# A change to a kernel

A Trainium2 kernel in raw Bass. Each change is traced through the code before it is run; then its result is given, and at the end why.

## The inputs

The reference program's inputs, by name, type and shape:

~~~text
L0_attn_x: float32 [8, 256, 128]
L0_attn_wq_sem: float32 [128, 64]
L0_attn_wk_sem: float32 [128, 64]
L0_attn_wq_geo: float32 [128, 64]
L0_attn_wk_geo: float32 [128, 64]
L0_attn_wv: float32 [128, 128]
L0_attn_wo: float32 [128, 128]
L0_attn_k_sem_null: float32 [64]
L0_attn_k_geo_null: float32 [64]
L0_attn_v_null: float32 [128]
L0_ffn_attn_norm_w: float32 [128]
L0_ffn_ffn_norm_w: float32 [128]
L0_ffn_qkv_w: float32 [128, 1536]
L0_ffn_qkv_b: float32 [1536]
L0_ffn_proj_w: float32 [1024, 128]
L0_ffn_proj_b: float32 [128]
L0_ffn_attn_sink: float32 [16]
L0_ffn_gate_w: float32 [128, 32]
L0_ffn_gate_b: float32 [32]
L0_ffn_W_up: float32 [32, 128, 256]
L0_ffn_W_down: float32 [32, 128, 128]
~~~

## The kernel

This version passes the check below. Parts that the changes do not touch are left out, as marked.

~~~python
import math
from contextlib import ExitStack
import numpy as np
import concourse.bass as bass
from concourse import mybir
ACT = mybir.ActivationFunctionType
ALU = mybir.AluOpType
AX = mybir.AxisListType
F32 = mybir.dt.float32
F32R = mybir.dt.float32r
BF16 = mybir.dt.bfloat16
U32 = mybir.dt.uint32
BATCH, T, D = 8, 256, 128
P = 128
TILES = BATCH * T // P
TOKENS = BATCH * T
H = 16
G = 4
KV, DH = 4, 64
QB = H * DH // P
KB = KV * DH // P
HD = 4
VD = 8
E, TOPK, DFF = 32, 4, 128
# ... lines 25 to 29 left out
CHUNKS = TOKENS // 512
W_QK, W_SWAP = 0, (QB + KB) * P
W_V = 2 * (QB + KB) * P
W_PROJ = W_V + KV * DH
W_GATE = W_PROJ + QB * D
W_END = W_GATE + E
M_Q, M_QS, M_K, M_KS, M_V, M_O, M_END = (P * i for i in range(7))
C_B, C_BS, C_W1, C_W2, C_NULL, C_END = 0, QB + KB, 2 * (QB + KB), 2 * (QB + KB) + 1, 2 * (QB + KB) + 2, 2 * (QB + KB) + 3
R_BV = 0
R_PB = R_BV + KV * DH
R_SINK = R_PB + D
R_GB = R_SINK + H
R_VN = R_GB + E
R_END = R_VN + P
T_FFN, T_MID = 0, 4 * T
T_ID = 8 * T
# ... lines 46 to 52 stand in the diff
    def rotary(angle, scale, signs):
        return [f32(scale) * np.cos(angle), f32(scale) * np.sin(angle) * signs]
    inv = (f32(1.0) / f32(150000.0) ** (np.arange(0, DH, 2, dtype=f32) / f32(DH))).astype(f32)
    angle = ((pos / f32(32.0))[None, :] * inv[:, None]).astype(f32)
    dim = np.arange(P) % DH
    angle = angle[dim // 2]
    sign = np.where(dim % 2 == 0, -1.0, 1.0).astype(f32)[:, None]
    ffn = rotary(angle, DH ** -0.5, sign) + rotary(angle, 1.0, sign)
    inv = (f32(1.0) / f32(10000.0) ** (np.arange(0, HD, 2, dtype=f32) / f32(HD))).astype(f32)
    angle = (pos[None, :] * inv[:, None]).astype(f32)
    dim = np.arange(P // 2) % HD
    angle = np.concatenate([np.zeros((P // 2, T), f32), angle[dim % (HD // 2)]])
    sign = np.concatenate([np.ones(P // 2), np.where(dim < HD // 2, -1.0, 1.0)]).astype(f32)[:, None]
    mid = rotary(angle, HD ** -0.5, sign) + rotary(angle, 1.0, sign)
    head = (np.arange(P)[:, None] % (P // 2) // HD == np.arange(H)[None, :]).astype(f32)
    iota = np.tile(np.arange(E, dtype=f32), (P, 1))
    table = np.concatenate(ffn + mid + [np.eye(P, dtype=f32), head, iota], axis=1)
# ... lines 70 to 77 stand in the diff
        self.sems, self.past = sems, past
    def __getitem__(self, name):
        return self.sems[name]
    def at(self, name, value):
# ... lines 82 to 88 stand in the diff
    base_ready=(1, 0), x1_ready=(2, 2), square_ready=(2, 0), rms_step=(4, 0), h2_ready=(2, 0), h2T_ready=(2, 0),
    h2_split=(4, 0), gate_step=(10, 0), combine_step=(10, 0), top_shift=(2, 0), top_exp=(2, 0), )
PRIMED = ("combine_step", "exp_done", "pT_ready", "pT1_ready", "yraw_ready", "scores_full", "x1_ready", "h2_split")
EXPERT_SIGNALS = dict(
    combine_out=16, w_loaded0=8 * E, w_loaded1=8 * E, d_loaded0=8 * E, d_loaded1=8 * E, d_high=E, d_low=E, h_high=CHUNKS * E, h_low=CHUNKS * E, cb_loaded0=8 * E,
    cb_loaded1=8 * E, w_high=E, w_low=E, ug_full=CHUNKS * E,
    sg_ready=CHUNKS * E, hu_ready=CHUNKS * E, h_ready=CHUNKS * E, down_done=CHUNKS * E, y2T_ready0=2, y2T_ready1=2,
    turn_full=CHUNKS, turned=CHUNKS, cT_full=CHUNKS, cT_ready=CHUNKS)
class Use:
    def __init__(self, n, before):
        self.n, self.before, self.bank = n, before, n % 2
    def number(self, k):
        return self.n + self.before * k if self.before else self.n
    def turn(self, k):
        return self.n // 2 + self.before // 2 * k if self.before else self.n // 2
class Frame:
    def __init__(self, now, steps, weigh):
        self.now, self.steps, self.weigh = now, steps, weigh
    def unit(self, lag):
        for dk, s in self.now:
            if lag <= s < UNITS + lag:
                return dk, s - lag
        return None
class Layer:
    def __init__(self, ffn, signals):
        self.ffn, self.signals = ffn, signals
        self.ropes = QB + KB if ffn else 2
        self.width = DH if ffn else VD
        self.values = KV * DH if ffn else P
        self.lag = lag = 1 if ffn else 2
        self.turns = 2 if ffn else 1
        self.blocks = ["k0", "q0", "q1", "k1"] + [f"q{n}" for n in range(2, QB)] if ffn else ["k0", "q0"]
# ... lines 121 to 124 left out
        at = [4, 5, 5, 6, 6, 6, 7, 8, 9, 9, 10, 10, 10] if ffn else [5, 6, 6, 6, 7, 7, 7]
        self.slots = UNITS + 9 + lag
        steps = [[] for _ in range(self.slots)]
        for lt in range(4):
# ... lines 129 to 166 left out
def build(nc, x, table, masks, ffn_w, mid_w, columns, rows, w_up, w_down, out):
    combine_dram = [nc.dram_tensor(f"combine_{n}", (E, TOKENS), F32).ap() for n in range(2)]
    with ExitStack() as ctx:
        def sb(name, shape, dt=F32):
            return ctx.enter_context(nc.sbuf_tensor(name, shape, dt))
        def sem(name):
            return ctx.enter_context(nc.semaphore(name))
        ps = ctx.enter_context(nc.psum_tensor("ps", [P, 8, 512], F32))
        BANK_PT, BANK_MISC = 4, 6
        BANK_U, BANK_G, BANK_ACC = 0, 2, 4
        xr = sb("xr", [P, TILES * D])
        tb = sb("tb", [P, T_END])
        mk = sb("mk", [P, B_END], BF16)
        wf = sb("wf", [P, W_END])
        wm = sb("wm", [P, M_END])
        col = sb("col", [P, C_END])
        row = sb("row", [P, R_END])
# ... lines 184 to 199 left out
        rot_a = sb("rot_a", [P, 2, T])
# ... lines 201 to 246 left out
        down = sb("down", [P, 2, D])
        dnh = sb("dnh", [P, 2, D], F32R)
        dnl = sb("dnl", [P, 2, D], F32R)
        sg = yraw[:, 0, :].rearrange("p (n t) -> p n t", n=2)
        cb = shared[:, 0:2 * TOKENS].rearrange("p (s t) -> p s t", s=2)
        hu = shared[:, 2 * TOKENS:3 * TOKENS].rearrange("p (n t) -> p n t", n=4)
        he = shared[:, 3 * TOKENS:4 * TOKENS].rearrange("p (n t) -> p n t", n=4)
        cT = shared[0:E, 3 * TOKENS:4 * TOKENS]
# ... lines 255 to 261 stand in the diff
        mid_sems = {s: sem(f"mid_{s}") for s, n in ATTENTION_SIGNALS.items() if n[1]}
        ffn_sems = {s: sem(f"ffn_{s}") for s, n in ATTENTION_SIGNALS.items() if n[0]}
        expert_sems = {s: sem(f"expert_{s}") for s in EXPERT_SIGNALS}
        layers = [Layer(True, Signals(ffn_sems, {s: int(s in PRIMED) for s in ffn_sems})),
                  Layer(False, Signals(mid_sems, {s: int(s in PRIMED) for s in mid_sems})),
# ... lines 267 to 273 stand in the diff
            eng.drain().then_inc(phase_done, 1)
            eng.wait_ge(phase_done, ENGINES * (n + 1))
        def program(eng, attention, experts):
            attention(layers[0])
            phase(eng, 0)
            experts(0)
            phase(eng, 1)
            attention(layers[1])
            phase(eng, 2)
            attention(layers[2])
            phase(eng, 3)
            experts(1)
        def rounds(eng, body):
            body(0, "start")
            with eng.Fori(0, ROUNDS - 1) as k:
                body(k, "loop")
            body(ROUNDS - 1, "end")
        def take(k, steps, front_step, tail_step):
            for dk, (ahead, kind, arg), use in steps:
                kk = k + dk if dk else k
                bank = ps[:, BANK_MISC + use.bank, :]
                if ahead:
                    front_step(2 * kk + ahead, ahead % 2, bank, use.number(k), use.turn(k), use.bank, kind, arg)
# ... lines 297 to 301 left out
        def at_slot(frame, k, slots):
            for dk, s in frame.now:
                for n, slot in enumerate(slots):
                    if s == slot:
                        yield (k + dk if dk else k), n
# ... lines 307 to 313 left out
        def queries_by(L, i):
            return sum(name[0] == "q" for name in L.blocks[:i + 1])
        def later(b):
            return not (isinstance(b, int) and b == 0)
        def keys(lt):
            return P * (lt % 2 + 1)
        def score_view(n, lt):
            if lt % 2 == 0:
                return ps[:, 2 * (n % 2), :].rearrange("p (h k) -> p h k", h=4)
            return ps[:, 2 * (n % 2):2 * (n % 2) + 2, :].rearrange("p b (h k) -> p (b h) k", h=2)
# ... lines 324 to 337 stand in the diff
            def load_down(S, e, s):
                sp.dma_start(down[:, s, :], w_down[bass.ds(e, 1), :, :].rearrange("e f d -> f (e d)"))\
                    .then_inc(S[f"d_loaded{s}"], 16)
            def attention(L):
                if L.ffn:
                    for e in range(2):
                        load_up(moe[layers.index(L) // 2], e, e)
                        load_down(moe[layers.index(L) // 2], e, e)
            def experts(number):
                S = moe[number]
                dram = combine_dram[number]
                sp.wait_ge(*S.at("cT_ready", CHUNKS))
                sp.dma_start(dram, cT[:, :]).then_inc(S["combine_out"], 16)
                sp.wait_ge(*S.at("combine_out", 16))
                def load_weight(e, s):
                    sp.dma_start(cb[:, s, :], dram[bass.ds(e, 1), :].broadcast_to([P, TOKENS]))\
                        .then_inc(S[f"cb_loaded{s}"], 16)
                def load(e, s):
                    sp.wait_ge(*S.at("w_low", e - 1))
                    sp.wait_ge(*S.at("combine_out", 16))
                    load_up(S, e, s)
                    sp.wait_ge(*S.at("h_ready", CHUNKS * (e - 1)))
                    sp.wait_ge(*S.at("combine_out", 16))
                    load_weight(e, s)
                    sp.wait_ge(*S.at("d_low", e - 1))
                    sp.wait_ge(*S.at("combine_out", 16))
                    load_down(S, e, s)
                load_weight(0, 0)
                load_weight(1, 1)
                with sp.Fori(1, E // 2) as kk:
                    for s in range(2):
                        load(kk * 2 + s, s)
            program(sp, attention, experts)
            sp.wait_ge(*moe[1].at("turned", CHUNKS))
            sp.dma_start(out.rearrange("b (t p) d -> p (b t) d", p=P),
                         xr[:, :].rearrange("p (c d) -> p c d", d=D)).then_inc(stored, 16)
# ... lines 374 to 380 stand in the diff
                def front_step(b, par, misc, use, turn, bank, kind, i):
                    pe.wait_ge(*S.at(f"misc_free{bank}", turn))
                    if kind == "turn_x":
                        pe.wait_ge(*S.at("normed", 2 * b + 2))
                        for t in range(2):
                            last = pe.transpose(misc[:, t * P:(t + 1) * P], (hh if L.ffn else xn)[:, t, :], ident)
                    elif kind == "rope":
                        pe.wait_ge(*S.at("xT_ready", b + 1))
                        if L.ffn:
                            blk = block_of(L, i)
                            pair = wf[:, W_QK + blk * P:], wf[:, W_SWAP + blk * P:]
                        else:
                            pair = ((wm[:, M_K:], wm[:, M_KS:]), (wm[:, M_Q:], wm[:, M_QS:]))[i]
# ... lines 394 to 399 stand in the diff
                        pe.wait_ge(*S.at("q_ready", b + 1))
                        last = pe.matmul(misc[:, 0:H], qT[:, par, 0, i * P:(i + 1) * P], null_q[:, :],
                                         start=True, stop=True)
                    last.then_inc(S["misc_full"], 1)
                def tail_step(k, misc, use, turn, bank, kind, arg):
                    lt = arg[0] if kind == "turn_y" else arg
                    tile = 4 * k + lt
                    pe.wait_ge(*S.at(f"misc_free{bank}", turn))
                    if kind == "turn_y":
                        pe.wait_ge(*S.at("yn_ready", tile + 1))
                        blocks = 4 if L.ffn else 1
                        for n in range(blocks):
                            c = (arg[1] * blocks + n) * P
                            last = pe.transpose(misc[:, n * P:(n + 1) * P], yn[:, c:c + P], ident)
                    elif kind == "project":
                        pe.wait_ge(*S.at("yT_ready", L.turns * (tile + 1)))
                        blocks = QB if L.ffn else 1
                        for n in range(blocks):
                            w = wf[:, W_PROJ + n * D:W_PROJ + (n + 1) * D] if L.ffn else wm[:, M_O:M_O + D]
                            last = pe.matmul(misc[:, 0:D], yT[:, n * P:(n + 1) * P], w,
                                             start=(n == 0), stop=(n == blocks - 1))
                    elif kind == "turn_h":
                        pe.wait_ge(*S.at("h2_ready", tile + 1))
                        last = pe.transpose(misc[:, 0:P], h2[:, :], ident)
                    elif kind == "gate":
                        pe.wait_ge(*S.at("h2T_ready", tile + 1))
                        last = pe.matmul(misc[:, 0:E], h2T[:, :], wf[:, W_GATE:W_GATE + E], start=True, stop=True)
                    last.then_inc(S["misc_full"], 1)
                def scores(k, s, half):
# ... lines 429 to 437 left out
                    elif L.ffn:
                        pe.wait_ge(*S.at("q_ready", QB * b + 2 * g + 2))
                        pe.wait_ge(*S.at("k_ready", KB * b + g // 2 + 1))
                    else:
                        pe.wait_ge(*S.at("q_ready", b + 1))
                        pe.wait_ge(*S.at("k_ready", G * b + g + 1))
                    bank = 2 * (s % 2)
# ... lines 445 to 448 left out
                    heads = kpad[:, j, g, :, 0:keys(lt)] if L.ffn else \
                        kz[:, j, 4 * g + 2 * n:4 * g + 2 * n + 2, 0:keys(lt)]
                    if lt % 2 == 0:
                        if n == 0:
                            pe.matmul(ps[:, bank, :], mk[:, B_ID:B_ID + P], mk[:, B_M0:B_M0 + 512],
# ... lines 454 to 465 stand in the diff
                    lt = s // 4
                    pe.wait_ge(*S.at("exp_done", UNITS * k + s + 1))
                    pe.wait_ge(*S.at("pT_ready", UNITS * k + s))
                    if lt > 0:
                        pe.wait_ge(*S.at("pT1_ready", UNITS // 2 * k + 4 * (lt // 2) + (s % 4 if lt % 2 else 0)))
                    for c in range(keys(lt) // P):
                        for h in range(4):
                            last = pe.transpose(ps[:, BANK_PT + c, h * P:(h + 1) * P],
                                                prob[:, s % 4, h, c * P:(c + 1) * P], ident)
                    last.then_inc(S["pT_full"], 1)
                def weigh(k, s, y, turn, bank):
                    pe.wait_ge(*S.at(f"misc_free{bank}", turn))
# ... lines 478 to 483 left out
                    for h in range(4):
                        for c in range(keys(lt) // P):
                            at = g * DH if L.ffn else (4 * g + h) * VD
                            last = pe.matmul(y[:, h * w:(h + 1) * w], pT[:, s % 2, c, h * P:(h + 1) * P],
                                             v[:, j, c, at:at + w], start=(c == 0), stop=(c == lt % 2))
                    last.then_inc(S["misc_full"], 1)
                first_front(L, front_step)
                def body(k, part):
                    for frame in L.plan[part]:
                        if frame.unit(0):
                            dk, s = frame.unit(0)
# ... lines 495 to 498 left out
                        if frame.unit(L.lag + 1):
                            dk, s = frame.unit(L.lag + 1)
                            use = frame.weigh
                            weigh(k + dk if dk else k, s, ps[:, BANK_MISC + use.bank, :], use.turn(k), use.bank)
                        if frame.unit(L.lag):
                            dk, s = frame.unit(L.lag)
# ... lines 505 to 507 left out
            def experts(number):
# ... lines 509 to 517 left out
                def ups(kk, j, wait):
# ... lines 519 to 524 left out
                    for n, bank in enumerate((BANK_U, BANK_G)):
                        f = slice(n * DFF, (n + 1) * DFF)
                        to = ps[:, bank + two, :]
                        pe.matmul(to, uph[:, s, f], h2h[:, xs], start=True, stop=False)
                        pe.matmul(to, uph[:, s, f], h2l[:, xs], start=False, stop=False)
                        last = pe.matmul(to, upl[:, s, f], h2h[:, xs], start=False, stop=True)
                    last.then_inc(S["ug_full"], 1)
                def downs(kk, j, final):
# ... lines 533 to 536 left out
                    to = ps[:, BANK_ACC + c, :]
# ... lines 538 to 541 left out
                pe.wait_ge(*S.at("cT_ready", CHUNKS))
# ... lines 543 to 553 left out
                for n in range(TILES):
                    pe.wait_ge(*S.at(f"y2T_ready{n // 4 % 2}", n // 8 + 1))
                    last = pe.transpose(ps[:, n // 4, n % 4 * P:(n % 4 + 1) * P], y2T[:, n * P:(n + 1) * P], ident)
                    if n % 4 == 3:
                        last.then_inc(S["turn_full"], 1)
            program(pe, attention, experts)
        @block.vector
        def _(dve):
            for sems in (ffn_sems, mid_sems):
                for name in PRIMED:
                    if name in sems:
# ... lines 565 to 571 stand in the diff
            dve.memset(minus_one[:, :], -1.0)
            dve.memset(minus_half[:, :], -0.5).then_inc(prep, 1)
            dve.wait_ge(prep, 6)
            def attention(L):
                S = L.signals
                def statistics(b):
                    for t in range(2):
                        xt = xr[:, bass.ds(b * T + t * P, P)]
                        dve.bn_stats(stat[:, t, :], xt).then_inc(S["stats"], 1)
                def moments(b):
# ... lines 582 to 584 left out
                    dve.tensor_scalar(powers[:, 0, :], mv[:, :, 1], EPS, None, ALU.add).then_inc(S["pow_ready"], 1)
# ... lines 586 to 588 left out
                def norm(b):
# ... lines 590 to 594 left out
                    for t in range(2):
                        xt = xr[:, bass.ds(b * T + t * P, P)]
                        dve.tensor_scalar(xn[:, t, :], xt, mv[:, t, 0:1], rstd[:, 0, t:t + 1], ALU.subtract,
                                          ALU.mult).then_inc(S["xn_ready" if L.ffn else "normed"], 1)
                    if L.ffn:
                        for t in range(2):
                            xt = xr[:, bass.ds(b * T + t * P, P)]
                            dve.tensor_scalar(hh[:, t, :], xt, mv[:, t, 0:1], rstd[:, 1, t:t + 1], ALU.subtract,
                                              ALU.mult).then_inc(S["normed"], 1)
                def front_step(b, par, misc, use, turn, bank, kind, i):
                    if kind == "rope":
                        if L.ffn:
# ... lines 607 to 614 stand in the diff
                        is_key = L.blocks[i][0] == "k"
                        t0 = (T_FFN if L.ffn else T_MID) + (2 * T if is_key else 0)
                        for n, to in enumerate((rot_a, rot_b)):
                            src, angle = misc[:, n * T:(n + 1) * T], tb[:, t0 + n * T:t0 + (n + 1) * T]
                            if L.ffn:
# ... lines 620 to 632 stand in the diff
                                src = slice(64 * half, 64 * half + 64)
                                for place in range(2):
                                    dst = slice(64 * place, 64 * place + 64)
                                    last = dve.tensor_tensor(kpad[dst, par, 2 * kb + half, place, :],
                                                             rot_a[src, i % 2, :], rot_b[src, i % 2, :], ALU.add)
                            last.then_inc(S["k_ready"], 1)
                    elif kind == "value":
                        dve.wait_ge(*S.at("misc_full", use + 1))
                        if later(b):
                            dve.wait_ge(*S.at("yraw_ready", 8 * (b - 1)))
                        if L.ffn:
                            dve.tensor_tensor(v[:, par, i, :], misc[:, 0:KV * DH], row[:, R_BV:R_BV + KV * DH],
                                              ALU.add).then_inc(S["v_ready"], 1)
# ... lines 646 to 648 left out
                        dve.sem_inc(S[f"misc_free{bank}"], 1)
                    elif kind == "null":
                        dve.wait_ge(*S.at("misc_full", use + 1))
# ... lines 652 to 654 left out
                        dve.sem_inc(S[f"misc_free{bank}"], 1)
# ... lines 656 to 680 left out
                def tail_step(k, misc, use, turn, bank, kind, arg):
# ... lines 682 to 697 left out
                    elif kind == "gate":
# ... lines 699 to 703 left out
                        dve.sem_inc(S[f"misc_free{bank}"], 1)
                        dve.max(out=top8[:, :], in_=gl[:, :]).then_inc(S["gate_step"], 1)
                        dve.wait_ge(*S.at("gate_step", G0 + 2))
                        dve.tensor_scalar(ntop[:, :], top8[:, 0:1], -1.0, None, ALU.mult).then_inc(S["top_shift"], 1)
# ... lines 708 to 721 left out
                    dve.wait_ge(*S.at("h2_split", 2 * tile + 1))
                    dve.tensor_tensor(low, h2T[:, :], high.bitcast(F32), ALU.subtract).then_inc(S["h2_split"], 1)
                statistics(0)
                dve.wait_ge(*S.at("stats", 2))
# ... lines 726 to 731 stand in the diff
                        if frame.unit(0):
                            dk, s = frame.unit(0)
                            row_max(k + dk if dk else k, s)
                        for b, par in ahead_at(frame, k, part, 2 + L.lag):
                            moments(b)
                        if frame.unit(L.lag):
                            dk, s = frame.unit(L.lag)
# ... lines 739 to 753 left out
            def experts(number):
# ... lines 755 to 798 left out
                for c in (0, 2):
                    dve.wait_ge(*S.at("down_done", CHUNKS * (E - 1) + c + 1))
                    dve.tensor_copy(y2T[:, 512 * c:512 * c + 512], ps[:, BANK_ACC + c, :]).then_inc(S["y2T_ready0"], 1)
                for c in range(CHUNKS):
                    xt = xr[:, 512 * c:512 * c + 512]
                    dve.wait_ge(*S.at("turn_full", c + 1))
                    dve.scalar_tensor_tensor(xt, ps[:, c, :], 0.5, xt, ALU.mult, ALU.add).then_inc(S["turned"], 1)
# ... lines 806 to 812 stand in the diff
                def release(copied, value, bank):
                    act.wait_ge(*S.at(copied, value))
                    act.sem_inc(S[f"misc_free{bank}"], 1)
                def front_step(b, par, misc, use, turn, bank, kind, i):
                    if kind == "turn_x":
                        act.wait_ge(*S.at("misc_full", use + 1))
# ... lines 819 to 821 left out
                        else:
                            act.activation(xT[:, :], misc[:, 0:T], ACT.Copy).then_inc(S["xT_ready"], 1)
                        release("xT_ready", b + 1, bank)
                def exps(k, s):
                    lt, g = s // 4, s % 4
                    act.wait_ge(*S.at("shift_ready", UNITS * k + s + 1))
                    for h in range(4):
                        one = 4 * g + h
                        last = act.activation(prob[:, s % 4, h, 0:keys(lt)], score_view(s, lt)[:, h, :], ACT.Exp,
                                              bias=shift[:, lt % 2, one:one + 1],
                                              accum_out=total[:, lt % 2, one:one + 1])
                    last.then_inc(S["exp_done"], 1)
# ... lines 834 to 836 left out
                def copy_pT1(k, s):
                    act.wait_ge(*S.at("pT_full", UNITS * k + s + 1))
                    act.activation(pT[:, s % 2, 1, :], ps[:, BANK_PT + 1, :], ACT.Copy).then_inc(S["pT1_ready"], 1)
# ... lines 840 to 846 left out
                def tail_step(k, misc, use, turn, bank, kind, arg):
                    lt = arg[0] if kind == "turn_y" else arg
                    tile = 4 * k + lt
                    if kind == "turn_y":
                        n = 4 * P if L.ffn else P
                        act.wait_ge(*S.at("misc_full", use + 1))
# ... lines 853 to 859 left out
                    elif kind == "turn_h":
                        act.wait_ge(*S.at("misc_full", use + 1))
# ... lines 862 to 865 left out
                    elif kind == "gate":
                        act.wait_ge(*S.at("top_shift", tile + 1))
                        act.activation(etop[:, :], top8[:, 0:TOPK], ACT.Exp, bias=ntop[:, :], accum_out=esum[:, :])\
                            .then_inc(S["top_exp"], 1)
                first_front(L, front_step)
                def body(k, part):
                    for frame in L.plan[part]:
                        take(k, frame.steps[0:1], front_step, tail_step)
                        if frame.unit(L.lag + 1):
# ... lines 875 to 881 stand in the diff
                            dk, s = frame.unit(0)
# ... lines 883 to 888 stand in the diff
                S = moe[number]
                def silu(kk, j):
                    act.wait_ge(*S.at("ug_full", 8 * kk + j + 1))
                    act.activation(sg[:, j % 2, :], ps[:, BANK_G + j % 2, :], ACT.Silu).then_inc(S["sg_ready"], 1)
                for c in range(CHUNKS):
                    act.wait_ge(*S.at("cT_full", c + 1))
                    act.activation(cT[:, 512 * c:512 * c + 512], ps[0:E, c, :], ACT.Copy).then_inc(S["cT_ready"], 1)
                def high_part(kk, j):
                    act.wait_ge(*S.at("h_ready", 8 * kk + j + 1))
                    act.activation(heh[:, j % 4, :], he[:, j % 4, :], ACT.Copy).then_inc(S["h_high"], 1)
                silu(0, 0)
                def body(kk, last):
                    for j in range(8):
                        if not (last and j == 7):
                            silu(kk, j + 1)
                        high_part(kk, j)
                with act.Fori(0, E // 2 - 1) as kk:
                    body(kk, False)
                body(E // 2 - 1, True)
                for c in (1, 3):
                    act.wait_ge(*S.at("down_done", CHUNKS * (E - 1) + c + 1))
                    act.activation(y2T[:, 512 * c:512 * c + 512], ps[:, BANK_ACC + c, :], ACT.Copy)\
                        .then_inc(S["y2T_ready1"], 1)
# ... lines 912 to 930 stand in the diff
                            pool.tensor_tensor(kT[:, :], rot_a[:, 0, :], rot_b[:, 0, :], ALU.add)\
                                .then_inc(S["kT_ready"], 1)
                        else:
                            pool.tensor_tensor(qT[:, par, 0, :], rot_a[:, 1, :], rot_b[:, 1, :], ALU.add)\
                                .then_inc(S["q_ready"], 1)
                def residual_base(b, par):
# ... lines 937 to 939 left out
                    for t in range(2):
                        last = pool.tensor_tensor(base[:, par, t, :], xn[:, t, :], row[:, R_PB:R_PB + D], ALU.add)
                    last.then_inc(S["base_ready"], 1)
                def spread_keys(b, par, g):
                    pool.wait_ge(*S.at("kT_ready", b + 1))
                    shape = [P, 4, T]
                    pool.tensor_tensor(
                        kz[:, par, 4 * g:4 * g + 4, :], kT[:, :].unsqueeze(1).broadcast_to(shape),
                        head_mask[:, 4 * g:4 * g + 4].unsqueeze(2).broadcast_to(shape), ALU.mult)\
                        .then_inc(S["k_ready"], 1)
# ... lines 950 to 959 left out
                def rms_norm(k, lt):
                    tile = 4 * k + lt
                    pool.wait_ge(*S.at("square_ready", tile + 1))
                    pool.tensor_tensor(msq_eps[:, :], msq[:, :], eps[:, :], ALU.add).then_inc(S["rms_step"], 1)
                    pool.wait_ge(*S.at("rms_step", 2 * tile + 1))
                    pool.tensor_tensor(rms[:, :], msq_eps[:, :], minus_half[:, 0:1], ALU.pow)\
                        .then_inc(S["rms_step"], 1)
                    pool.wait_ge(*S.at("rms_step", 2 * tile + 2))
                    pool.tensor_tensor(h2[:, :], x1[:, :], rms[:, 0:1].broadcast_to([P, D]), ALU.mult).then_inc(S["h2_ready"], 1)
# ... lines 969 to 988 left out
                def normalise(k, lt):
                    tile = 4 * k + lt
                    w = L.width
                    shape = [P, H, w]
                    y = yraw[:, lt % 2, 0:H * w].rearrange("p (h w) -> p h w", h=H)
                    pool.wait_ge(*S.at("rinv_ready", tile + 1))
                    pool.wait_ge(*S.at("yraw_ready", UNITS * k + 4 * lt + 4))
                    if not L.ffn:
                        nv = nully[:, :].rearrange("p (h w) -> p h w", h=H)
                        vn = row[:, R_VN:R_VN + P].rearrange("p (h w) -> p h w", h=H)
                        pool.tensor_tensor(nv, vn, sexp[:, lt % 2, :].unsqueeze(2).broadcast_to(shape), ALU.mult)\
                            .then_inc(S["null_step"], 1)
                        pool.wait_ge(*S.at("null_step", 2 * tile + 1))
                        pool.tensor_tensor(y, y, nv, ALU.add).then_inc(S["null_step"], 1)
                        pool.wait_ge(*S.at("null_step", 2 * tile + 2))
                    pool.tensor_tensor(yn[:, 0:H * w].rearrange("p (h w) -> p h w", h=H), y,
                                       rinv[:, lt % 2, :].unsqueeze(2).broadcast_to(shape), ALU.mult)\
                        .then_inc(S["yn_ready"], 1)
# ... lines 1007 to 1009 left out
                first_front(L, front_step)
                if not L.ffn:
                    for g in range(G):
                        spread_keys(0, 0, g)
                def body(k, part):
# ... lines 1015 to 1023 stand in the diff
                            for b, par in ahead_at(frame, k, part, 6):
                                residual_base(b, par)
                        take(k, frame.steps, front_step, tail_step)
# ... lines 1027 to 1032 stand in the diff
                                    spread_keys(b, par, g)
                rounds(pool, body)
            def experts(number):
                S = moe[number]
                def scale(kk, j):
                    e, s, c = kk * 2 + j // 4, j // 4, j % 4
                    if c == 0:
                        pool.wait_ge(*S.at(f"cb_loaded{s}", (kk + 1) * 16))
                    pool.wait_ge(*S.at("hu_ready", 8 * kk + j + 1))
                    pool.tensor_tensor(he[:, j % 4, :], hu[:, j % 4, :], cb[:, s, 512 * c:512 * c + 512], ALU.mult)\
                        .then_inc(S["h_ready"], 1)
                with pool.Fori(0, E // 2) as kk:
                    for j in range(8):
                        scale(kk, j)
            program(pool, attention, experts)
def kernel(**inputs):
# ... lines 1049 to 1056 left out
    qkv, bias = a["ffn_qkv_w"], a["ffn_qkv_b"]
    nqk = (QB + KB) * P
    proj = a["ffn_proj_w"].reshape(QB, P, D).transpose(1, 0, 2).reshape(P, QB * D)
    ffn_w = np.concatenate([qkv[:, :nqk], partners(qkv[:, :nqk], 2, False), qkv[:, nqk:], proj, a["ffn_gate_w"]], axis=1)
# ... lines 1061 to 1063 left out
    mid_w = np.concatenate([joint("q", False), joint("q", True), joint("k", False), joint("k", True),
                            a["attn_wv"], a["attn_wo"]], axis=1)
    null = np.concatenate([a["attn_k_sem_null"], a["attn_k_geo_null"]])[:, None]
    columns = np.concatenate([bias[:nqk].reshape(-1, P).T, partners(bias[:nqk], 2, False).reshape(-1, P).T,
                              a["ffn_attn_norm_w"][:, None], a["ffn_ffn_norm_w"][:, None], null], axis=1)
    rows = np.concatenate([bias[nqk:], a["ffn_proj_b"], a["ffn_attn_sink"], a["ffn_gate_b"], a["attn_v_null"]])[None, :]
    table, masks = shape_constants()
# ... lines 1071 to 1082 left out
~~~

## The check

Each version is built for the chip and then run in the instruction-level simulator with its race detector on. The run must end, and the outputs must be finite and agree with the reference within bounds. A version can fail by a data race, a semaphore race, a deadlock, NaN or inf, wrong values, a read of memory that it has not written, or a refusal by the build. The simulator fills memory that was never written with NaN and refuses most reads of bytes that still belong to an earlier tile.

## Change 1, to the kernel above

~~~diff
--- before.py
+++ after.py
@@ -46,7 +46,7 @@
 T_HEAD = T_ID + P
 T_IOTA = T_HEAD + H
 T_END = T_IOTA + E
-B_ID, B_M0, B_M1F, B_M1M, B_END = 0, P, P + 512, P + 1024, P + 1536
+B_ID, B_M0, B_M1, B_END = 0, P, P + 512, P + 1024
 def shape_constants():
     f32 = np.float32
     pos = np.arange(T, dtype=f32)
@@ -70,8 +70,7 @@
     query, key = np.arange(P)[:, None], np.arange(P)[None, :]
     future = np.where(key > query, MASKED, 0.0)
     stale = np.where(P + query - key > WINDOW, MASKED, 0.0)
-    none = np.zeros((P, P))
-    masks = [np.eye(P)] + [future] * 4 + [stale, future] * 2 + [none, future] * 2
+    masks = [np.eye(P)] + [future] * 4 + [stale, future] * 2
     return np.ascontiguousarray(table, dtype=f32), np.concatenate(masks, axis=1).astype(np.dtype("bfloat16"))
 class Signals:
     def __init__(self, sems, past):
@@ -82,7 +81,7 @@
         return self.sems[name], value + self.past[name]
 ATTENTION_SIGNALS = dict(
     stats=(2, 2), moments=(2, 2), pow_ready=(2, 1), rstd=(1, 1), xn_ready=(2, 0), normed=(2, 2), xT_ready=(1, 1),
-    misc_full=(31, 19), misc_free0=(15.5, 9.5), misc_free1=(15.5, 9.5), ab_ready=(20, 4), q_ready=(8, 1), kT_ready=(0, 1), k_ready=(2, 4),
+    misc_full=(31, 19), misc_free0=(15.5, 9.5), misc_free1=(15.5, 9.5), cos_ready=(10, 2), q_ready=(8, 1), kT_ready=(0, 1), k_ready=(2, 4),
     v_ready=(2, 2), null_ready=(0, 2), scores_full=(8, 8), rowmax=(8, 8), shift_ready=(8, 8), exp_done=(8, 8),
     pT_full=(8, 8), pT_ready=(8, 8), pT1_ready=(4, 4), yraw_ready=(8, 8), sink_shift=(2, 2),
     sink_exp=(2, 2), denom=(2, 2), rinv_ready=(2, 2), null_step=(0, 4), yn_ready=(2, 2), yT_ready=(4, 2),
@@ -255,7 +254,9 @@
         heh = sb("heh", [P, 4, 512], F32R)
         hel = sb("hel", [P, 4, 512], F32R)
         y2T = cb[:, 0, :]
-        loaded = sem("loaded")
+        loaded_first = sem("loaded_first")
+        loaded_second = sem("loaded_second")
+        loaded_third = sem("loaded_third")
         prep = sem("prep")
         phase_done = sem("phase_done")
         stored = sem("stored")
@@ -267,7 +268,7 @@
                   Layer(True, Signals(ffn_sems, {s: int(s in PRIMED) + int(BATCH * ATTENTION_SIGNALS[s][0])
                                                  for s in ffn_sems}))]
         moe = [Signals(expert_sems, {s: 0 for s in expert_sems}), Signals(expert_sems, EXPERT_SIGNALS)]
-        LOADS = 7
+        LOADS = 6, 2, 3
         ENGINES = 5
         PHASES = ("ffn0", "experts0", "mid", "ffn1", "experts1")
         def phase(eng, n):
@@ -324,14 +325,21 @@
         block = ctx.enter_context(nc.Block())
         @block.sync
         def _(sp):
-            sp.dma_start(xr[:, :].rearrange("p (c d) -> p c d", d=D),
-                         x.rearrange("b (t p) d -> p (b t) d", p=P)).then_inc(loaded, 16)
-            sp.dma_start(tb[:, :], table).then_inc(loaded, 16)
-            sp.dma_start(col[:, :], columns).then_inc(loaded, 16)
-            sp.dma_start(row[:, :], rows.broadcast_to([P, R_END])).then_inc(loaded, 16)
-            sp.dma_start(wf[:, :], ffn_w).then_inc(loaded, 16)
-            sp.dma_start(mk[:, :], masks).then_inc(loaded, 16)
-            sp.dma_start(wm[:, :], mid_w).then_inc(loaded, 16)
+            tokens = x.rearrange("b (t p) d -> p (b t) d", p=P)
+            stream = xr[:, :].rearrange("p (c d) -> p c d", d=D)
+            def load(to, source, group):
+                sp.dma_start(to, source).then_inc(group, 16)
+            load(stream[:, 0:4, :], tokens[:, 0:4, :], loaded_first)
+            load(tb[:, T_ID:T_END], table[:, T_ID:T_END], loaded_first)
+            load(col[:, :], columns, loaded_first)
+            load(row[:, :], rows.broadcast_to([P, R_END]), loaded_first)
+            load(wf[:, 0:W_V], ffn_w[:, 0:W_V], loaded_first)
+            load(tb[:, T_FFN:T_MID], table[:, T_FFN:T_MID], loaded_first)
+            load(wf[:, W_V:W_END], ffn_w[:, W_V:W_END], loaded_second)
+            load(mk[:, :], masks, loaded_second)
+            load(stream[:, 4:TILES, :], tokens[:, 4:TILES, :], loaded_third)
+            load(tb[:, T_MID:T_ID], table[:, T_MID:T_ID], loaded_third)
+            load(wm[:, :], mid_w, loaded_third)
             def load_up(S, e, s):
                 sp.dma_start(up[:, s, :], w_up[bass.ds(e, 1), :, :].rearrange("e d f -> d (e f)"))\
                     .then_inc(S[f"w_loaded{s}"], 16)
@@ -374,7 +382,7 @@
             sp.wait_ge(stored, 16)
         @block.tensor
         def _(pe):
-            pe.wait_ge(loaded, 16 * LOADS)
+            pe.wait_ge(loaded_first, 16 * LOADS[0])
             pe.wait_ge(prep, 6)
             def attention(L):
                 S = L.signals
@@ -394,6 +402,8 @@
                         for n, w in enumerate(pair):
                             last = pe.matmul(misc[:, n * T:(n + 1) * T], w[:, 0:P], xT[:, :], start=True, stop=True)
                     elif kind == "value":
+                        if not later(b) and L is layers[0]:
+                            pe.wait_ge(loaded_second, 16 * LOADS[1])
                         w = wf[:, W_V:W_V + KV * DH] if L.ffn else wm[:, M_V:M_V + P]
                         last = pe.matmul(misc[:, 0:L.values], xT[:, i * P:(i + 1) * P], w, start=True, stop=True)
                     elif kind == "null":
@@ -454,12 +464,17 @@
                                       start=True, stop=False)
                         to = ps[:, bank, 256 * n:256 * n + 256]
                     else:
-                        m = B_M1F if L.ffn else B_M1M
-                        pe.matmul(ps[:, bank + n, :], mk[:, B_ID:B_ID + P], mk[:, m:m + 512],
-                                  start=True, stop=False)
+                        if L.ffn:
+                            pe.matmul(ps[:, bank + n, :], mk[:, B_ID:B_ID + P], mk[:, B_M1:B_M1 + 512],
+                                      start=True, stop=False)
                         to = ps[:, bank + n, :]
-                    last = pe.matmul(to.rearrange("p (h k) -> p h k", h=2), q, heads, start=False,
-                                     stop=(lt % 2 == 1 or n == 1))
+                    to = to.rearrange("p (h k) -> p h k", h=2)
+                    behind = not L.ffn and lt % 2 == 1
+                    last = pe.matmul(to, q, heads, start=behind, stop=not behind and (lt % 2 == 1 or n == 1))
+                    if behind:
+                        last = pe.matmul(to[:, :, P:T], mk[:, B_ID:B_ID + P],
+                                         mk[:, B_M0:B_M0 + 2 * P].rearrange("p (h k) -> p h k", h=2),
+                                         start=False, stop=True)
                     if half:
                         last.then_inc(S["scores_full"], 1)
                 def turn_probs(k, s):
@@ -565,7 +580,7 @@
                         dve.sem_inc(sems[name], 1)
             dve.memset(kpad[:, :, :, :, :], 0.0).then_inc(prep, 1)
             dve.memset(bf_zero[:, :], 0.0).then_inc(prep, 1)
-            dve.wait_ge(loaded, 16 * LOADS)
+            dve.wait_ge(loaded_first, 16 * LOADS[0])
             dve.tensor_scalar(neg_sink[:, :], row[:, R_SINK:R_SINK + H], -1.0, None, ALU.mult).then_inc(prep, 1)
             dve.tensor_scalar(null_q[:, :], head_mask, col[:, C_NULL:C_NULL + 1], None, ALU.mult).then_inc(prep, 1)
             dve.memset(eps[:, :], EPS).then_inc(prep, 1)
@@ -607,8 +622,10 @@
                             if i < 2:
                                 if later(b):
                                     dve.wait_ge(*S.at("q_ready", QB * b))
-                            elif queries_by(L, i - 2):
+                            elif L.blocks[i - 2][0] == "q":
                                 dve.wait_ge(*S.at("q_ready", QB * b + queries_by(L, i - 2)))
+                            else:
+                                dve.wait_ge(*S.at("k_ready", KB * b + i - 1 - queries_by(L, i - 2)))
                         else:
                             dve.wait_ge(*S.at("q_ready" if i else "kT_ready", b))
                         dve.wait_ge(*S.at("misc_full", use + 1))
@@ -620,13 +637,13 @@
                                 blk = block_of(L, i)
                                 bias = col[:, C_B + blk:C_B + blk + 1] if n == 0 else \
                                     col[:, C_BS + blk:C_BS + blk + 1]
-                                dve.scalar_tensor_tensor(to[:, i % 2, :], src, bias, angle, ALU.add, ALU.mult)\
-                                    .then_inc(S["ab_ready"], 1)
+                                last = dve.scalar_tensor_tensor(to[:, i % 2, :], src, bias, angle, ALU.add, ALU.mult)
                             else:
-                                dve.tensor_tensor(to[:, i, :], src, angle, ALU.mult).then_inc(S["ab_ready"], 1)
-                        dve.wait_ge(*S.at("ab_ready", 2 * (L.ropes * b + i + 1)))
-                        dve.sem_inc(S[f"misc_free{bank}"], 1)
+                                last = dve.tensor_tensor(to[:, i, :], src, angle, ALU.mult)
+                            last.then_inc(S[f"misc_free{bank}" if n else "cos_ready"], 1)
                         if L.ffn and is_key:
+                            dve.wait_ge(*S.at("cos_ready", L.ropes * b + i + 1))
+                            dve.wait_ge(*S.at(f"misc_free{bank}", turn + 1))
                             dve.wait_ge(*S.at("scores_full", 8 * (b - 1) if later(b) else 0))
                             kb = int(L.blocks[i][1:])
                             for half in range(2):
@@ -726,6 +743,8 @@
                 moments(0)
                 norm(0)
                 first_front(L, front_step)
+                if L is layers[0]:
+                    dve.wait_ge(loaded_third, 16 * LOADS[2])
                 def body(k, part):
                     for frame in L.plan[part]:
                         take(k, frame.steps[0:1], front_step, tail_step)
@@ -806,7 +825,7 @@
             program(dve, attention, experts)
         @block.scalar
         def _(act):
-            act.wait_ge(loaded, 16 * LOADS)
+            act.wait_ge(loaded_first, 16 * LOADS[0])
             act.wait_ge(prep, 6)
             def attention(L):
                 S = L.signals
@@ -875,7 +894,8 @@
                             dk, s = frame.unit(L.lag + 1)
                             use = frame.weigh
                             copy_y(k + dk if dk else k, s, ps[:, BANK_MISC + use.bank, :], use.number(k), use.bank)
-                        if frame.unit(L.lag) and frame.unit(L.lag)[1] // 4 % 2:
+                        copies = frame.unit(L.lag) and frame.unit(L.lag)[1] // 4 % 2
+                        if copies and L.lag > 1:
                             dk, s = frame.unit(L.lag)
                             copy_pT1(k + dk if dk else k, s)
                         if frame.unit(0):
@@ -883,6 +903,9 @@
                             exps(k + dk if dk else k, s)
                         for kk, lt in at_slot(frame, k, (4, 8, 12, 16)):
                             sink_exp(kk, lt)
+                        if copies and L.lag == 1:
+                            dk, s = frame.unit(L.lag)
+                            copy_pT1(k + dk if dk else k, s)
                         take(k, frame.steps[1:], front_step, tail_step)
                 rounds(act, body)
             def experts(number):
@@ -912,19 +935,21 @@
             program(act, attention, experts)
         @block.gpsimd
         def _(pool):
-            pool.wait_ge(loaded, 16 * LOADS)
+            pool.wait_ge(loaded_first, 16 * LOADS[0])
             pool.wait_ge(prep, 6)
             def attention(L):
                 S = L.signals
                 def front_step(b, par, misc, use, turn, bank, kind, i):
                     if kind == "rope" and L.ffn and L.blocks[i][0] == "q":
-                        pool.wait_ge(*S.at("ab_ready", 2 * (L.ropes * b + i + 1)))
+                        pool.wait_ge(*S.at("cos_ready", L.ropes * b + i + 1))
+                        pool.wait_ge(*S.at(f"misc_free{bank}", turn + 1))
                         if later(b):
                             pool.wait_ge(*S.at("scores_full", 8 * (b - 1)))
                         pool.tensor_tensor(qT[:, par, block_of(L, i), :], rot_a[:, i % 2, :], rot_b[:, i % 2, :], ALU.add)\
                             .then_inc(S["q_ready"], 1)
                     if kind == "rope" and not L.ffn:
-                        pool.wait_ge(*S.at("ab_ready", 2 * (2 * b + i + 1)))
+                        pool.wait_ge(*S.at("cos_ready", L.ropes * b + i + 1))
+                        pool.wait_ge(*S.at(f"misc_free{bank}", turn + 1))
                         if later(b):
                             pool.wait_ge(*S.at("scores_full", 8 * (b - 1)))
                         if i == 0:
@@ -1015,9 +1040,6 @@
                     for frame in L.plan[part]:
                         for kk, lt in at_slot(frame, k, [4 * lt + 5 + L.lag for lt in range(4)]):
                             normalise(kk, lt)
-                        if L.ffn:
-                            for kk, lt in at_slot(frame, k, (10, 14, 18, 22)):
-                                rms_norm(kk, lt)
                         for b, par in ahead_at(frame, k, part, 2 + L.lag):
                             root(b)
                         if L.ffn:
@@ -1027,6 +1049,8 @@
                         if L.ffn:
                             for kk, lt in at_slot(frame, k, (13, 17, 21, 25)):
                                 combine(kk, lt)
+                            for kk, lt in at_slot(frame, k, (9, 13, 17, 21)):
+                                rms_norm(kk, lt)
                         if not L.ffn:
                             for g in range(G):
                                 for b, par in ahead_at(frame, k, part, 6 + g):
~~~

### Trace

1. The hunks, in order.
   - Mask columns: `B_M1F`/`B_M1M` become `B_M1`, `B_END` = P+1024, and the `[none, future]` part is dropped.
   - `ab_ready=(20, 4)` becomes `cos_ready=(10, 2)`.
   - `loaded` becomes `loaded_first`, `loaded_second` and `loaded_third`, with counts 6, 2, 3; the DMAs are split.
   - PE: new start wait, a `loaded_second` wait in `value`, and mid odd-`lt` scores reordered (mask last).
   - DVE: start wait, rot_a/rot_b reuse wait, increments of `cos_ready` and `misc_free`, key waits, and a `loaded_third` wait.
   - ACT: start wait; `copy_pT1` after `exps` and `sink_exp` when lag is 1.
   - Pool: start wait, waits on `cos_ready` and `misc_free`, and `rms_norm` moved to slots 9, 13, 17, 21 at the end of the frame.

2. Load coverage. First group: xr tiles 0..3, tb `T_ID:T_END`, col, row, wf `0:W_V`, tb `T_FFN:T_MID`, six DMAs, waited at 96. Second: wf `W_V:W_END`, mk, waited at 32. Third: xr tiles 4..15, tb `T_MID:T_ID`, wm, waited at 48. The slices tile each buffer: tb 0..4T, 4T..8T, 8T..end; wf without a gap. Each wait asks for the group's full total, so it cannot be met by a mix of partial DMAs. The Trainium skill's DMA page warns of exactly such intermediate values; none is used.

3. Who reads the first group early? PE `ident` is at `T_ID` and `head_mask` at `T_HEAD`, both in it. `pair` for ropes ends at 2(QB+KB)P = `W_V`. Its `:` slice is open-ended, but `w[:, 0:P]` cuts it; the last block ends at `W_V` exactly. DVE `statistics(0)` reads columns 0..255, and batch 1 reads 256..511, within tiles 0..3. The angle for FFN is in 0..4T. All are loaded.

4. Does PE read mk or `W_PROJ` before `loaded_second`? `if not later(b) and L is layers[0]` fires when b is the integer 0, which is the call in `first_front`, placed before `body`. The body of `first_front` is left out, but `at` has 13 entries for 1 turn, 10 ropes and 2 values, so value steps belong to the front. Scores, which first read `mk[:, B_ID...]`, come in `body`. PE waits in program order, so both pieces are covered.

5. Third group. DVE waits after `first_front` and before any `body` frame, so `statistics(2)` and later see xr. Could another engine read tiles 4.. earlier? The printed attention readers of xr are on DVE. wm is read by PE in "mid", after two `phase` barriers that follow DVE's wait; DVE itself reads `T_MID`. The order is transitive and closes.

6. Mid scores, odd `lt`. For n=0: `to` is bank+0, 512 columns viewed as h=2, k=256. `heads` is `kz[..., 2 heads, 0:256]`, 512 columns, with `start=True`, stop False. Then the mask goes to `to[:, :, P:T]`, [2,128], from mk `B_M0:B_M0+256`, two copies of `future`, `start=False`. The old mask was zero for the first 128 keys and `future` for the rest, so the sum is equal. The PSUM page says `start` clears the bank's bits and sets those written; the first matmul writes all 512 columns, so the mask adds everywhere it lands. n=1 owns bank+1, so no bits are cleared under an open group. `last` is the mask matmul, and PE matmuls complete in program order, so `scores_full` covers both.
   The even case keeps start False and stop at n==1. The FFN odd case keeps mask first, `start=behind` False, stop True, with `B_M1` = P+512 and stale, future twice, ending at P+1024 = `B_END`.

7. `misc_free` by instruction. A rope on DVE: op n=0 increments `cos_ready`, op n=1 increments `misc_free{bank}`. PE waits only for `misc_free`; may op 0 still be reading misc? The PSUM page calls the queue strict FIFO, and the vector page says the next op does not start until the pipe empties when held; an unheld one starts earlier. Op 1's last element is streamed after op 0's whole read stream, and op 0 has no longer path. Its completion therefore stands for both reads. Consumers of rot_a wait `cos_ready` too.

8. Counts. `cos_ready` gets one per rope: 10 per FFN batch, 2 in mid, matching `L.ropes * b + i + 1`. First: 1; b=3, i=4: 35; last: 80; past for layer 2 is 80. `misc_free` is unprimed. The use with turn 0 is freed to value 1, so `turn + 1` is this rope's own increment. FFN has 31·8 = 248 uses, 124 per bank, matching int(8·15.5).

9. Can two increments of `misc_free{bank}` race now that one sits on an instruction and others are `sem_inc` by DVE or ACT? Each later increment follows `misc_full` for its use, and PE posted that only after waiting `turn` on the same bank. The chain is serial; a later `sem_inc` cannot overtake. Pool's wait of turn+1 has one possible meeting increment.

10. rot slot reuse, blocks k0,q0,q1,k1,q2... i=2: `k_ready` ≥ KB·b + 1; DVE incremented that at i=0. i=3: q0, `q_ready` 1. i=4: q1, 2. i=5: block 3 is k1, so 5−1−2 = 2, already posted by DVE. i=9: block 7 is q5, value 6. i<2 with b>0 waits QB·b, covering blocks 8 and 9. No wait points at future work. Key adds wait `cos_ready` and `misc_free` turn+1, both posted by the two ops just issued.

11. ACT reorder for lag 1. Frame s: copy_y(s−2), exps(s), sink_exp, copy_pT1(s−1). Does exps(s) need that copy? It waits `shift_ready`, from the row max of scores(s), which PE issues before turning s−1. Weighing s−2 needs the copy from frame s−1, already issued. At slot 8 `sink_exp` comes before copy_pT1(7); its wait is left out, but its producers feed on row maxima by name. pT slot (s−1)%2 was last read by weigh(s−3), whose `misc_full` copy_y already awaited in frame s−1. No cycle appears.

12. Pool `rms_norm`. Between the end of frame 9 and the old place in frame 10 lies only `normalise` at 4·1+6 = 10. So rms_norm(0) now precedes normalise(1). A cycle would need square(0) to depend on `yn_ready` of tile 1. The tail schedule is left out; tile 0's projection needs `yT_ready` of tile 0 and `misc_free` of its bank, and square follows it. At 13, `combine(0)` is still before rms_norm(1), so its wait on the gate of tile 0 covers PE's read of h2 before the overwrite. `rms_step` values 2·tile+1 and +2 keep their order. Slots 17 and 21 fall in the next round's frames 1 and 5 with the same relation.

13. Space shrinks in mk by 1 KiB per partition; semaphores grow by two (`loaded` split into three), and the named sets stay under the 256 on the core, of which some are reserved.

14. Forecast: no fault found. The riskiest new access is PE's rewrite of a misc bank after only the second rope op's increment, closed by DVE's in-order queue; next is the earlier `rms_norm`, whose tail slots are unseen. A pass is expected, with a hang there as the leftover risk.

Verdict before the run: it passes the check (chance of passing: 86 in 100).

### Result

The version passed the check.

## Why change 1 passed

A near version failed with a data race:

~~~text
RaceCondition: Single-core race (core 0)
WRITE(rot_a) without proper synchronization with prior op READ(rot_a) which is DVE instruction #21, but this WRITE is only synchronized with DVE instructions through #19.
Prior Instruction I-1563 : DVE TensorTensor out=[dt.float32@kpad_set+262400:[[4096, 64], [1, 256]]] in=[dt.float32@rot_a_set:[[512, 64], [1, 256]], dt.float32@rot_b_set:[[512, 64], [1, 256]]] op=AluOpType.add 
[cut]
~~~

From that version to this one (the hunks that bear on the fault; 18 others are left out):

~~~diff
--- before.py
+++ after.py
@@ -601,6 +623,8 @@
                                 if later(b):
                                     dve.wait_ge(*S.at("q_ready", QB * b))
-                            elif queries_by(L, i - 2):
+                            elif L.blocks[i - 2][0] == "q":
                                 dve.wait_ge(*S.at("q_ready", QB * b + queries_by(L, i - 2)))
+                            else:
+                                dve.wait_ge(*S.at("k_ready", KB * b + i - 1 - queries_by(L, i - 2)))
                         else:
                             dve.wait_ge(*S.at("q_ready" if i else "kT_ready", b))
~~~

The place most easily broken is the reuse of a `rot_a`/`rot_b` slot, `i % 2`, after a key block. For k0 (i=0) DVE issues four adds from slot 0 into `kpad`; at i=2 it writes slot 0 again.

In the kernel before the change, DVE waited on `ab_ready` after every rope. The wait after i=1 followed later DVE instructions, so it likely covered the k0 adds too. The near version's rope code is not printed, but a write ordered only through #19 fits code with no DVE wait after a query rope. Its diff shows that it kept only `elif queries_by(L, i - 2)`. For i=2 that is 0, so nothing was waited for.

Its message names that pair's reader: `kpad_set+262400` is 64·4096 + 256, partition 64, head 0, place 1. This is the k0 add with half 0 and place 1, reading slot 0. The write was ordered only through DVE #19, not #21. That the write is the i=2 rope is likely, since the message does not print it.

The passing version adds `dve.wait_ge(*S.at("k_ready", KB * b + i - 1 - queries_by(L, i - 2)))`: value 1 at i=2 and 2 at i=5 for b=0. `k_ready` sits on the last of the four adds. The rule comes from the message; the Vector engine page likewise warns that the DRAIN does not make a dependent DVE pair safe. Its measured case is read-after-write, while this is write-after-read.

On a chip. No chip run of this version is shown, and a pass in the simulator leaves that open.

The trace in hindsight. The forecast was right. Step 10 decided it: its targets 1, 1, 2, 2 and 6 for i=2, 3, 4, 5 and 9 recount correctly. It tested them mainly for deadlock, though, and did not say that dropping the DVE wait on `ab_ready` had made the `k_ready` branch necessary. Step 14 therefore named the misc bank and `rms_norm` as the riskiest places, while the near version's run points at `rot_a`. Steps 4, 11 and 12 rest on left-out lines: the body of `first_front`, the wait in `sink_exp`, and the tail schedule with the wait in `combine`. The pass settles these doubts for the simulator only.

To carry over. When a DVE wait on its own completion semaphore is removed, list every earlier DVE read it also ordered, here the key adds on a two-slot buffer, and check that each later slot write has a wait reaching them.
